# Transformer block: linear attention, then a ternary-weight feed-forward network

A Trainium2 kernel in raw Bass, and a series of changes to it. Each change is traced through the code, then its result is given.

The kernel runs two phases, joined by the DRAM tensor `x1_scratch`. `attention_phase` walks over `NB` batches two at a time: the tensor engine forms products from high and low float parts, the vector, scalar and GPSIMD engines do the softmaxes, splits and normalisations, and the sync engine moves data. `feed_forward_phase` walks in the same way over `NK` blocks of four token tiles, with two buffers for `x1`, `x1c`, `z`, `hps` and `yps`. Each engine has its own instruction stream, with a `Fori` over pairs of batches or blocks and the remaining pairs written out. Within a phase, order between streams comes only from semaphores that count up through the whole phase: most waits ask for a count computed from the batch or block number, both for data to be ready and for a buffer to be free again.

## The inputs

The reference program's inputs, by name, type and shape:

~~~text
L0_attn_x: float32 [8, 1024, 256]
L0_attn_Wq: float32 [256, 256]
L0_attn_bq: float32 [256]
L0_attn_Wk: float32 [256, 256]
L0_attn_bk: float32 [256]
L0_attn_Wv: float32 [256, 256]
L0_attn_bv: float32 [256]
L0_attn_Wo: float32 [256, 256]
L0_attn_bo: float32 [256]
L0_attn_ln_g: float32 [256]
L0_attn_ln_b: float32 [256]
L0_ffn_ln1_g: float32 [256]
L0_ffn_ln1_b: float32 [256]
L0_ffn_w1: float32 [1024, 256]
L0_ffn_b1: float32 [1024]
L0_ffn_ln2_g: float32 [1024]
L0_ffn_ln2_b: float32 [1024]
L0_ffn_w2: float32 [256, 1024]
L0_ffn_b2: float32 [256]
~~~

## The kernel

This version passes the check below. Parts that the changes do not touch are left out, as marked.

~~~python
from contextlib import ExitStack
import numpy as np
import concourse.bass as bass
from concourse import mybir
F32 = mybir.dt.float32
F32R = mybir.dt.float32r
ALU = mybir.AluOpType
ACT = mybir.ActivationFunctionType
AX_X = mybir.AxisListType.X
P = 128
EPS = 1e-5
VEC = {}
_at = 0
for _name, _n in (("bk", 2), ("ln_g", 2), ("ln_b", 2), ("ln1_g", 2), ("ln1_b", 2),
                  ("b1", 8), ("ln2_g", 8), ("ln2_b", 8)):
    VEC[_name] = (_at, _n)
    _at += _n
NVEC = _at
ROW = {"bq": 0, "bv": 1, "bo": 2, "b2": 3}
def attention_phase(nc, x_tok, x_chan, wq, wk, wv, wo, vecs_d, rows_d, ident_d, mask_d, x1_scratch):
    NB, _, T, C = x_tok.shape
    N = T * P
    CH = C // P
    D = 16
    HEADS = C // D
    PAIRS = T // 2
    GROUP = 4
    NG = T // GROUP
    RW = C + P
    assert NB % 2 == 0 and CH == 2 and T == 8
    with ExitStack() as ctx:
        def sb(name, shape, dt=F32):
            return ctx.enter_context(nc.sbuf_tensor(name, shape, dt))
        def sem(name):
            return ctx.enter_context(nc.semaphore(name))
        ring = ctx.enter_context(nc.psum_tensor("ring", [P, 4, 512], F32))
        qps = ctx.enter_context(nc.psum_tensor("qps", [P, 2, 512], F32))
        stA = ctx.enter_context(nc.psum_tensor("stA", [P, 512], F32))
        stB = ctx.enter_context(nc.psum_tensor("stB", [P, 512], F32))
# ... lines 40 to 84 left out
        nhalf = sb("nhalf", [P, T])
        fence = sb("fence", [P, 1])
        xt_in = [sem(f"xt_in{n}") for n in range(2)]
        xc_in = [sem(f"xc_in{n}") for n in range(2)]
        w_in = sem("w_in")
        v_in = sem("v_in")
        consts, half_ok = sem("consts"), sem("half_ok")
        w_scaled = sem("w_scaled")
        w_split_hi = sem("w_split_hi")
        w_split = sem("w_split")
        rows_mm = sem("rows_mm")
        rows_ok = sem("rows_ok")
        xc_hi_ok, xc_lo_ok = sem("xc_hi_ok"), sem("xc_lo_ok")
# ... lines 98 to 112 left out
        Z_CREDIT = T
        def vec(name, c):
            return vecs[:, VEC[name][0] + c:VEC[name][0] + c + 1]
        def s_cols(c):
            return (0, P) if c == 0 else (C, RW)
        def m_cols(c):
            return (P, RW) if c == 0 else (0, C)
        def split3(a_hi, a_lo, b_hi, b_lo):
            return ((a_hi, b_hi), (a_lo, b_hi), (a_hi, b_lo))
        def batches(eng, body):
            with eng.Fori(0, NB // 2 - 1) as i:
                for par in range(2):
                    body(2 * i + par, i, par, True)
            for par in range(2):
                body(NB - 2 + par, NB // 2 - 1, par, par == 0)
        def nxt(i, par):
            return (i, 1) if par == 0 else (i + 1, 0)
        block = ctx.enter_context(nc.Block())
        @block.sync
        def _(sp):
            sp.dma_start(w_raw[:, 0], wq).then_inc(w_in, 16)
            sp.dma_start(vecs[:], vecs_d).then_inc(v_in, 16)
            sp.dma_start(rows[:], rows_d).then_inc(v_in, 16)
            sp.dma_start(xc[:, 0], x_chan[0]).then_inc(xc_in[0], 16)
            for n, w in ((1, wk), (2, wv), (3, wo)):
                sp.dma_start(w_raw[:, n], w).then_inc(w_in, 16)
            sp.dma_start(ident[:], ident_d).then_inc(v_in, 16)
            sp.dma_start(mask[:], mask_d).then_inc(v_in, 16)
            sp.dma_start(xt[:, 0], x_tok[0]).then_inc(xt_in[0], 16)
            def step(b, i, par, has_next):
                if has_next:
                    ni, npar = nxt(i, par)
                    nb = b + 1 if isinstance(b, int) else sp.snap(b + 1)
                    sp.wait_ge(xc_lo_ok, b)
                    sp.dma_start(xc[:, npar], x_chan[bass.ds(nb, 1)].rearrange("o p c n -> (o p) c n")
                                 ).then_inc(xc_in[npar], 16)
                    sp.wait_ge(z_ok, Z_CREDIT + T * b)
                    sp.dma_start(xt[:, npar], x_tok[bass.ds(nb, 1)].rearrange("o p t c -> (o p) t c")
                                 ).then_inc(xt_in[npar], 16)
                for g in range(NG):
                    sp.wait_ge(x1_ok, T * b + GROUP * (g + 1))
                    sp.dma_start(x1_scratch[bass.ds(b, 1), :, g * GROUP:(g + 1) * GROUP].rearrange(
                        "o p t c -> (o p) t c"), z[:, g * GROUP:(g + 1) * GROUP]).then_inc(x1_out, 16)
            batches(sp, step)
            sp.wait_ge(x1_out, 16 * NG * NB)
        @block.gpsimd
        def _(pool):
            nc.gpsimd.memset(nhalf[:], -0.5).then_inc(half_ok, 1)
            def chan_lo(b, par, n):
                pool.wait_ge(xc_in[par], 16 * n)
                pool.wait_ge(xc_hi_ok, b + 1)
                nc.gpsimd.tensor_tensor(xc_lo[:], xc[:, par], xc_hi[:].bitcast(F32), ALU.subtract
                                        ).then_inc(xc_lo_ok, 1)
            def tok_lo(b, par, n):
                pool.wait_ge(xt_in[par], 16 * n)
                pool.wait_ge(xt_hi_ok, b + 1)
                nc.gpsimd.tensor_tensor(xt_lo[:], xt[:, par], xt_hi[:].bitcast(F32), ALU.subtract
                                        ).then_inc(xt_lo_ok, 1)
            def tok_c(b, par):
                pool.wait_ge(xt_lo_ok, b + 1)
                if isinstance(b, int) and b == 0:
                    pool.wait_ge(rows_ok, 2)
                nc.gpsimd.tensor_tensor(xt[:, par], xt[:, par],
                                        c_row[:].rearrange("p (o c) -> p o c", o=1).to_broadcast([P, T, C]),
                                        ALU.add).then_inc(xt_c_ok, 1)
            def q_normalise(b, g):
                pool.wait_ge(q_inv, NG * b + g + 1)
                v = qw[:, g * GROUP:(g + 1) * GROUP].rearrange("p t (h d) -> p (t h) d", d=D)
                nc.gpsimd.tensor_tensor(
                    v, v, qinv[:, g].rearrange("p (h o) -> p h o", o=1).to_broadcast([P, GROUP * HEADS, D]),
                    ALU.mult).then_inc(q_norm, 1)
            def rstd(out, var, ready, n, done, g):
                pool.wait_ge(ready, n)
                gs = slice(g * GROUP, (g + 1) * GROUP)
                nc.gpsimd.tensor_tensor(out[:, gs], var[:, gs], nhalf[:, gs], ALU.pow).then_inc(done, 1)
            pool.wait_ge(half_ok, 1)
            chan_lo(0, 0, 1)
            tok_lo(0, 0, 1)
            tok_c(0, 0)
            for g in range(NG):
                q_normalise(0, g)
            def step(b, i, par, has_next):
                ni, npar = nxt(i, par)
                if has_next:
                    pool.wait_ge(k_mm, CH * (b + 1))
                    chan_lo(b + 1, npar, ni + 1)
                    pool.wait_ge(xe_mm, b + 1)
                    tok_lo(b + 1, npar, ni + 1)
                rstd(rsA, veA, a_eps, NG * b + 1, a_rstd, 0)
                if has_next:
                    q_normalise(b + 1, 0)
                rstd(rsZ, veZ, z_eps, NG * b + 1, z_rstd, 0)
                if has_next:
                    tok_c(b + 1, npar)
                rstd(rsA, veA, a_eps, NG * b + 2, a_rstd, 1)
                rstd(rsZ, veZ, z_eps, NG * b + 2, z_rstd, 1)
                if has_next:
                    q_normalise(b + 1, 1)
            batches(pool, step)
        @block.scalar
        def _(act):
            def chan_hi(b, par, n):
                act.wait_ge(xc_in[par], 16 * n)
                nc.scalar.copy(xc_hi[:], xc[:, par]).then_inc(xc_hi_ok, 1)
            def tok_hi(b, par, n):
                act.wait_ge(xt_in[par], 16 * n)
                nc.scalar.copy(xt_hi[:], xt[:, par]).then_inc(xt_hi_ok, 1)
            def q_exponent(b, g):
                act.wait_ge(q_sub, PAIRS * b + 2 * (g + 1))
                v = qw[:, g * GROUP:(g + 1) * GROUP]
                nc.scalar.activation(v, v, ACT.Exp).then_inc(q_exp, 1)
            chan_hi(0, 0, 1)
            tok_hi(0, 0, 1)
            for g in range(NG):
                q_exponent(0, g)
            def step(b, i, par, has_next):
                ni, npar = nxt(i, par)
                for c in range(CH):
                    act.wait_ge(k_bias, CH * b + c + 1)
                    act.wait_ge(et_tr, PAIRS * b)
                    act.wait_ge(e_inv, CH * b)
                    nc.scalar.activation(ek[:, c], ring[:, 2 * c:2 * c + 2].rearrange("p a n -> p (a n)"),
                                         ACT.Exp, bias=kbias[:, c:c + 1], accum_out=esum[:, c:c + 1]
                                         ).then_inc(k_exp, 1)
                if has_next:
                    chan_hi(b + 1, npar, ni + 1)
                act.wait_ge(ap_mm, T * b)
                for n in range(PAIRS):
                    act.wait_ge(pt_tr, PAIRS * b + n + 1)
                    c, g = n // NG, n % NG
                    nc.scalar.copy(pt_hi[:, c, g * 512:(g + 1) * 512], ring[:, n]).then_inc(pt_hi_ok, 1)
                act.wait_ge(xe_mm, b)
                for n in range(PAIRS):
                    act.wait_ge(et_tr, PAIRS * b + n + 1)
                    nc.scalar.copy(et_hi[:, 2 * n:2 * n + 2].rearrange("p t c -> p (t c)"), ring[:, n]
                                   ).then_inc(et_hi_ok, 1)
                act.wait_ge(xe_mm, b + 1)
                act.wait_ge(s_mm, b)
                nc.scalar.copy(xe_hi[:].rearrange("p a c -> p (a c)"), stA[:]).then_inc(xe_hi_ok, 1)
                act.wait_ge(st_tr, b + 1)
                act.wait_ge(m_mm, b)
                nc.scalar.copy(st_hi[:].rearrange("p a c -> p (a c)"), stA[:, 0:C]).then_inc(st_hi_ok, 1)
                act.wait_ge(m_cent, CH * (b + 1))
                nc.scalar.copy(r_hi[:], r_f[:]).then_inc(r_hi_ok, 1)
                if has_next:
                    tok_hi(b + 1, npar, ni + 1)
                    q_exponent(b + 1, 0)
                for g in range(NG):
                    act.wait_ge(z_nmr, NG * b + g + 1)
                    act.wait_ge(z_rstd, NG * b + g + 1)
                    for t in range(g * GROUP, (g + 1) * GROUP):
                        nc.scalar.activation(z[:, t], z[:, t], ACT.Identity, bias=nmr[:, t:t + 1],
                                             scale=rsZ[:, t:t + 1]).then_inc(x1_ok, 1)
                    if g == 0 and has_next:
                        q_exponent(b + 1, 1)
            batches(act, step)
        @block.vector
        def _(dve):
            nc.vector.memset(ones[:], 1.0).then_inc(consts, 1)
            nc.vector.memset(part[:].bitcast(F32), 1.0 / P).then_inc(consts, 1)
            nc.vector.memset(veZ[:], 1.0).then_inc(z_ok, Z_CREDIT)
            def split_lo(out, full, hi):
# ... lines 275 to 295 left out
            def q_centre(b, v):
                dve.wait_ge(q_mm, PAIRS * b + v + 1)
                src = qps[:, v % 2].rearrange("p (h d) -> p h d", d=D)
                nc.vector.tensor_reduce(qmx[:, v % 2], src, AX_X, ALU.max).then_inc(q_max, 1)
                dve.wait_ge(q_max, PAIRS * b + v + 1)
                nc.vector.tensor_tensor(
                    qw[:, 2 * v:2 * v + 2].rearrange("p t (h d) -> p (t h) d", d=D), src,
                    qmx[:, v % 2].rearrange("p (h o) -> p h o", o=1).to_broadcast([P, 2 * HEADS, D]),
                    ALU.subtract).then_inc(q_sub, 1)
            def q_denominator(b, g):
                dve.wait_ge(q_exp, NG * b + g + 1)
                nc.vector.tensor_reduce(qsum[:, g], qw[:, g * GROUP:(g + 1) * GROUP].rearrange(
                    "p t (h d) -> p (t h) d", d=D), AX_X, ALU.add).then_inc(q_sum, 1)
                dve.wait_ge(q_sum, NG * b + g + 1)
                nc.vector.reciprocal(qinv[:, g], qsum[:, g]).then_inc(q_inv, 1)
            for v in range(PAIRS):
                q_centre(0, v)
            for g in range(NG):
                q_denominator(0, g)
            def step(b, i, par, has_next):
                for c in range(CH):
                    dve.wait_ge(k_mm, CH * b + c + 1)
                    dve.wait_ge(k_exp, CH * b)
                    nc.vector.tensor_reduce(kmx[:, c:c + 1], ring[:, 2 * c:2 * c + 2].rearrange(
                        "p a n -> p (a n)"), AX_X, ALU.max).then_inc(k_max, 1)
                    dve.wait_ge(k_max, CH * b + c + 1)
                    nc.vector.tensor_tensor(kbm[:, c:c + 1], kmx[:, c:c + 1], vec("bk", c), ALU.add
                                            ).then_inc(k_maxb, 1)
                    dve.wait_ge(k_maxb, CH * b + c + 1)
                    nc.vector.tensor_tensor(kbias[:, c:c + 1], vec("bk", c), kbm[:, c:c + 1], ALU.subtract
                                            ).then_inc(k_bias, 1)
                for n in range(PAIRS):
                    dve.wait_ge(pt_hi_ok, PAIRS * b + n + 1)
                    c, g = n // NG, n % NG
                    seg = slice(g * 512, (g + 1) * 512)
                    split_lo(pt_lo[:, c, seg], ring[:, n], pt_hi[:, c, seg]).then_inc(pt_lo_ok, 1)
                for c in range(CH):
                    dve.wait_ge(k_exp, CH * b + c + 1)
                    nc.vector.reciprocal(einv[:, c:c + 1], esum[:, c:c + 1]).then_inc(e_inv, 1)
                for n in range(PAIRS):
                    dve.wait_ge(et_hi_ok, PAIRS * b + n + 1)
                    split_lo(et_lo[:, 2 * n:2 * n + 2].rearrange("p t c -> p (t c)"), ring[:, n],
                             et_hi[:, 2 * n:2 * n + 2].rearrange("p t c -> p (t c)")).then_inc(et_lo_ok, 1)
# ... lines 339 to 341 left out
                if has_next:
                    q_centre(b + 1, 0)
                dve.wait_ge(s_mm, b + 1)
                dve.wait_ge(e_inv, CH * (b + 1))
                for c in range(CH):
                    nc.vector.scalar_tensor_tensor(
                        out=s_f[:, c], in0=stB[:, c * C + c * P:c * C + (c + 1) * P], scalar=einv[:, c:c + 1],
                        in1=rows[:, ROW["bv"], c * P:(c + 1) * P], op0=ALU.mult, op1=ALU.add).then_inc(s_norm, 1)
                dve.wait_ge(s_norm, CH * (b + 1))
                dve.wait_ge(r_lo_ok, b)
                for c in range(CH):
                    s0, s1 = s_cols(c)
                    nc.vector.tensor_tensor(r_f[:, c, s0:s1], s_f[:, c], mask[:], ALU.mult).then_inc(s_mask, 1)
                dve.wait_ge(s_mask, CH * (b + 1))
                for c in range(CH):
                    s0, s1 = s_cols(c)
                    nc.vector.tensor_reduce(srow[:, c:c + 1], r_f[:, c, s0:s1], AX_X, ALU.add).then_inc(s_sum, 1)
                dve.wait_ge(s_sum, CH * (b + 1))
                nc.vector.tensor_scalar(nmean[:], srow[:], -1.0 / C, None, ALU.mult).then_inc(s_mean, 1)
                if has_next:
                    q_centre(b + 1, 1)
                dve.wait_ge(st_hi_ok, b + 1)
                split_lo(st_lo[:].rearrange("p a c -> p (a c)"), stA[:, 0:C],
                         st_hi[:].rearrange("p a c -> p (a c)")).then_inc(st_lo_ok, 1)
                dve.wait_ge(m_mm, b + 1)
                dve.wait_ge(s_mean, b + 1)
                for c in range(CH):
                    m0, m1 = m_cols(c)
                    nc.vector.scalar_tensor_tensor(
                        out=r_f[:, c, m0:m1], in0=u_row[:], scalar=nmean[:, c:c + 1],
                        in1=stB[:, c * C:(c + 1) * C], op0=ALU.mult, op1=ALU.add).then_inc(m_cent, 1)
                dve.wait_ge(r_hi_ok, b + 1)
                split_lo(r_lo[:], r_f[:], r_hi[:]).then_inc(r_lo_ok, 1)
                if has_next:
                    q_centre(b + 1, 2)
                    q_denominator(b + 1, 0)
                for g in range(NG):
                    ts = range(g * GROUP, (g + 1) * GROUP)
                    gs = slice(g * GROUP, (g + 1) * GROUP)
                    for t in ts:
                        dve.wait_ge(ap_mm, T * b + t + 1)
                        nc.vector.bn_stats(bnA[:, t], ring[:, t % 4].rearrange("p (a c) -> p a c", c=P)[:, 0:4:3]
                                           ).then_inc(a_stat, 1)
# ... lines 385 to 388 left out
                    dve.wait_ge(a_var, T * b + GROUP * (g + 1))
                    nc.vector.tensor_scalar(veA[:, gs], mvA[:, gs, 1], EPS, None, ALU.add).then_inc(a_eps, 1)
                    if g == 0 and has_next:
                        q_centre(b + 1, 3)
                    dve.wait_ge(a_rstd, NG * b + g + 1)
                    dve.wait_ge(xt_c_ok, b + 1)
                    dve.wait_ge(x1_out, 16 * NG * b)
                    for t in ts:
                        nc.vector.scalar_tensor_tensor(
                            out=z[:, t], in0=ring[:, t % 4, P:P + C], scalar=rsA[:, t:t + 1],
                            in1=xt[:, par, t], op0=ALU.mult, op1=ALU.add).then_inc(z_ok, 1)
                    for t in ts:
                        dve.wait_ge(z_ok, Z_CREDIT + T * b + t + 1)
# ... lines 402 to 406 left out
                    dve.wait_ge(z_var, T * b + GROUP * (g + 1))
                    nc.vector.tensor_scalar(veZ[:, gs], mvZ[:, gs, 1], EPS, None, ALU.add).then_inc(z_eps, 1)
                    dve.wait_ge(z_rstd, NG * b + g + 1)
                    nc.vector.scalar_tensor_tensor(
                        out=nmr[:, gs], in0=mvZ[:, gs, 0], scalar=-1.0, in1=rsZ[:, gs],
                        op0=ALU.mult, op1=ALU.mult).then_inc(z_nmr, 1)
                if has_next:
                    q_denominator(b + 1, 1)
            batches(dve, step)
        @block.tensor
        def _(pe):
            pe.wait_ge(consts, 2)
            pe.wait_ge(w_scaled, 2 * CH)
            pe.wait_ge(v_in, 64)
            for dst, src in ((stA, w_raw[:, 3]), (stB, lnb_wo[:])):
                for c in range(CH):
                    last = nc.tensor.matmul(dst[:, 0:C], ones[:], src[:, c], start=(c == 0), stop=(c == CH - 1))
            last.then_inc(rows_mm, 1)
            pe.wait_ge(w_split, 2)
            def q_product(b, v):
                pe.wait_ge(xc_hi_ok, b + 1)
                pe.wait_ge(xc_lo_ok, b + 1)
                if not (isinstance(b, int) and PAIRS * b + v - 1 <= 0):
                    pe.wait_ge(q_sub, PAIRS * b + v - 1)
                for h in range(2):
                    t = 2 * v + h
                    out = qps[:, v % 2, h * C:(h + 1) * C]
                    nc.tensor.matmul(out, part[:], bq_hi[:], start=(h == 0), stop=False, skip_group_check=True)
                    nc.tensor.matmul(out, part[:], bq_lo[:], start=False, stop=False, skip_group_check=True)
                    for c in range(CH):
                        ts = slice(t * P, (t + 1) * P)
                        for k, (a, w) in enumerate(split3(xc_hi[:, c, ts], xc_lo[:, c, ts],
                                                          w_hi[:, 0, c], w_lo[:, 0, c])):
                            last = nc.tensor.matmul(out, a, w, start=False, stop=(c == CH - 1 and k == 2),
                                                    skip_group_check=True)
                last.then_inc(q_mm, 1)
            for v in range(PAIRS):
                q_product(0, v)
            def step(b, i, par, has_next):
# ... lines 446 to 464 left out
                def state_product(n):
                    pe.wait_ge(et_lo_ok, PAIRS * b + n + 1)
                    for t in (2 * n, 2 * n + 1):
                        for a in range(CH):
                            as_ = slice(a * P, (a + 1) * P)
                            for k, (x, e) in enumerate(split3(xt_hi[:, t, as_], xt_lo[:, t, as_],
                                                              et_hi[:, t], et_lo[:, t])):
                                last = nc.tensor.matmul(
                                    stA[:, a * C:(a + 1) * C], x, e, start=(t == 0 and a == 0 and k == 0),
                                    stop=(t == T - 1 and k == 2), skip_group_check=True)
                    return last
                for n in range(PAIRS):
                    pe.wait_ge(pt_lo_ok, PAIRS * b + n + 1)
                    for h in range(2):
                        for c in range(CH):
                            t = 2 * n + h
                            last = nc.tensor.transpose(ring[:, n, h * C + c * P:h * C + (c + 1) * P],
                                                       ek[:, c, t * P:(t + 1) * P], ident[:])
                    last.then_inc(et_tr, 1)
                    if n == 0:
                        pe.wait_ge(xt_lo_ok, b + 1)
                        pe.wait_ge(st_lo_ok, b)
                    if n >= 1:
                        state_product(n - 1)
                state_product(PAIRS - 1).then_inc(xe_mm, 1)
                if has_next:
                    q_product(b + 1, 0)
                pe.wait_ge(xe_lo_ok, b + 1)
                pe.wait_ge(m_cent, CH * b)
                for d in range(CH):
                    for a in range(CH):
                        ds = slice(d * P, (d + 1) * P)
                        for k, (l, r) in enumerate(split3(xe_hi[:, a, ds], xe_lo[:, a, ds],
                                                          w_hi[:, 2, a], w_lo[:, 2, a])):
                            last = nc.tensor.matmul(stB[:, d * C:(d + 1) * C], l, r,
                                                    start=(d == 0 and a == 0 and k == 0),
                                                    stop=(a == CH - 1 and k == 2), skip_group_check=True)
                last.then_inc(s_mm, 1)
                if has_next:
                    q_product(b + 1, 1)
# ... lines 505 to 508 left out
                last.then_inc(st_tr, 1)
                pe.wait_ge(st_lo_ok, b + 1)
                for c in range(CH):
                    for k, (l, r) in enumerate(split3(st_hi[:, c], st_lo[:, c], w_hi[:, 3, c], w_lo[:, 3, c])):
                        last = nc.tensor.matmul(stB[:, c * C:(c + 1) * C], l, r, start=(c == 0 and k == 0),
                                                stop=(k == 2), skip_group_check=True)
                last.then_inc(m_mm, 1)
                if has_next:
                    q_product(b + 1, 2)
# ... lines 518 to 533 left out
def feed_forward_phase(nc, x1_scratch, w1, w2, vecs_d, rows_d, ident_d, out):
    NB, _, T, C = x1_scratch.shape
    CH = C // P
    F = w1.shape[2]
    FC = F // P
    TB = 4
    TOK = TB * P
    NK = NB * T // TB
    DEPTH = 4
    LAG = 3
    POOL_SQ = 3
    assert NK % 2 == 0 and T == 2 * TB
    with ExitStack() as ctx:
        def sb(name, shape, dt=F32):
            return ctx.enter_context(nc.sbuf_tensor("ff_" + name, shape, dt))
        def sem(name):
            return ctx.enter_context(nc.semaphore("ff_" + name))
        hps = ctx.enter_context(nc.psum_tensor("hps", [P, 2, TOK], F32))
        tps = ctx.enter_context(nc.psum_tensor("tps", [P, 2, TOK], F32))
        yps = ctx.enter_context(nc.psum_tensor("yps", [P, 2, TB, C], F32))
# ... lines 554 to 586 left out
        rsH = sb("rsH", [P, TB])
        gain = sb("gain", [P, TB])
        yc = sb("yc", [P, TB, C])
        nhalf = sb("nhalf", [P, TB])
        fence = sb("fence", [P, 1])
        x1_in = [sem(f"x1_in{n}") for n in range(2)]
        w_in, v_in, consts, half_ok = sem("w_in"), sem("v_in"), sem("consts"), sem("half_ok")
        w_abs, w_sum, w_mean, w_scale, w_step = (sem(s) for s in ("w_abs", "w_sum", "w_mean", "w_scale", "w_step"))
        w_neg, w_pos, w_tern, w_sc2 = (sem(s) for s in ("w_neg", "w_pos", "w_tern", "w_sc2"))
        fold_mm, fold_t, fold_ok = sem("fold_mm"), sem("fold_t"), sem("fold_ok")
        n_stat, n_var, n_eps, n_rstd, n_ok = (sem(s) for s in ("n_stat", "n_var", "n_eps", "n_rstd", "n_ok"))
        x1c_ok = sem("x1c_ok")
        ht_tr, ht_hi_ok, ht_lo_ok = (sem(s) for s in ("ht_tr", "ht_hi_ok", "ht_lo_ok"))
        h_mm, gelu_ok, hi_ok, lo_ok, sq_ok = (sem(s) for s in ("h_mm", "gelu_ok", "hi_ok", "lo_ok", "sq_ok"))
        y_mm = sem("y_mm")
        sum_g, sum_p, sum_q = sem("sum_g"), sem("sum_p"), sem("sum_q")
        r_tr, r_sum, r_mean, r_sq, r_var, r_eps, r_rstd, r_gain = (
            sem(s) for s in ("r_tr", "r_sum", "r_mean", "r_sq", "r_var", "r_eps", "r_rstd", "r_gain"))
        yc_ok, z_ok, z_stat, z_var, z_eps, z_rstd, z_nmr, o_ok = (
            sem(s) for s in ("yc_ok", "z_ok", "z_stat", "z_var", "z_eps", "z_rstd", "z_nmr", "o_ok"))
        o_out = [sem(f"o_out{n}") for n in range(2)]
        Q_ADDS = FC - POOL_SQ
        P_ADDS = POOL_SQ - 1
        def vec(name, c):
            return vecs[:, VEC[name][0] + c:VEC[name][0] + c + 1]
        def blocks(eng, body):
            for par in range(2):
                body(par, 0, par, par == 0, False)
            with eng.Fori(1, NK // 2 - 1) as i:
                for par in range(2):
                    body(2 * i + par, i, par, False, False)
            for par in range(2):
                body(NK - 2 + par, NK // 2 - 1, par, False, par == 1)
        block = ctx.enter_context(nc.Block())
        @block.sync
        def _(sp):
            sp.dma_start(w1f[:], w1).then_inc(w_in, 16)
            sp.dma_start(w2f[:], w2).then_inc(w_in, 16)
            sp.dma_start(x1[:, 0], x1_scratch[0, :, 0:TB]).then_inc(x1_in[0], 16)
            sp.dma_start(vecs[:], vecs_d).then_inc(v_in, 16)
            sp.dma_start(rows[:], rows_d).then_inc(v_in, 16)
            sp.dma_start(ident[:], ident_d).then_inc(v_in, 16)
            def step(k, i, par, first, last):
                if not last:
                    if not first:
                        sp.wait_ge(n_ok, TB * k)
                        sp.wait_ge(x1c_ok, k)
                    src = x1_scratch[bass.ds(i, 1), :, TB:T] if par == 0 else x1_scratch[bass.ds(i + 1, 1), :, 0:TB]
                    sp.dma_start(x1[:, 1 - par], src.rearrange("o p t c -> (o p) t c")).then_inc(x1_in[1 - par], 16)
                if not first:
                    store(sp, k - 1, i if par == 1 else i - 1, 1 - par)
            def store(sp, k, i, par):
                dst = out.rearrange("b p t c -> (b p) t c")[bass.ds(i * P, P), par * TB:(par + 1) * TB]
                sp.wait_ge(o_ok, TB * (k + 1))
                sp.dma_start(dst, z[:, par]).then_inc(o_out[par], 16)
            blocks(sp, step)
            store(sp, NK - 1, NK // 2 - 1, 1)
            for par in range(2):
                sp.wait_ge(o_out[par], 8 * NK)
        @block.gpsimd
        def _(pool):
            nc.gpsimd.memset(nhalf[:], -0.5).then_inc(half_ok, 1)
            pool.wait_ge(half_ok, 1)
            def pow_half(o, v, ready, n, done):
                pool.wait_ge(ready, n)
                nc.gpsimd.tensor_tensor(o[:], v[:], nhalf[:], ALU.pow).then_inc(done, 1)
            def keep_residual(k, par, n):
                pool.wait_ge(x1_in[par], 16 * n)
                if isinstance(k, int) and k == 0:
                    pool.wait_ge(fold_ok, 3)
                if not (isinstance(k, int) and k < 2):
                    pool.wait_ge(z_ok, TB * (k - 1))
                nc.gpsimd.tensor_tensor(x1c[:, par], x1[:, par],
                                        c_row[:].rearrange("p (o c) -> p o c", o=1).to_broadcast([P, TB, C]),
                                        ALU.add).then_inc(x1c_ok, 1)
            pow_half(rs1, ve1, n_eps, 1, n_rstd)
            def step(k, i, par, first, last):
                keep_residual(k, par, i + 1)
                if not first:
                    tail_rstd(k - 1, 0)
                for m in range(1, FC):
                    pool.wait_ge(gelu_ok, FC * k + m + 1)
                    if m > 1:
                        pool.wait_ge(sum_g, (FC - 1) * k + m - 1)
                    elif not (isinstance(k, int) and k < 2):
                        pool.wait_ge(r_tr, k - 1)
                    a = gel[:, 0] if m == 1 else acc[:, par, 0]
                    nc.gpsimd.tensor_tensor(acc[:, par, 0], a, gel[:, m], ALU.add).then_inc(sum_g, 1)
                    if 1 <= m < POOL_SQ:
                        pool.wait_ge(sq_ok, FC * k + m + 1)
                        if m > 1:
                            pool.wait_ge(sum_p, P_ADDS * k + m - 1)
                        elif not first:
                            pool.wait_ge(sum_q, Q_ADDS * k)
                        a = sq[:, 0] if m == 1 else accp[:]
                        nc.gpsimd.tensor_tensor(accp[:], a, sq[:, m], ALU.add).then_inc(sum_p, 1)
                    if m == 3 and not first:
                        tail_rstd(k - 1, 1)
                    if m == 5 and not last:
                        pow_half(rs1, ve1, n_eps, k + 2, n_rstd)
            def tail_rstd(k, part):
                if part == 0:
                    return
                pow_half(rsH, var, r_eps, k + 1, r_rstd)
                pow_half(rsZ, veZ, z_eps, k + 1, z_rstd)
            blocks(pool, step)
            tail_rstd(NK - 1, 1)
        @block.scalar
        def _(act):
            def ht_high(k, par):
                for c in range(CH):
                    act.wait_ge(ht_tr, CH * k + c + 1)
                    nc.scalar.activation(ht_hi[:, par, c], tps[:, c], ACT.Copy, scale=vec("ln1_g", c)
                                         ).then_inc(ht_hi_ok, 1)
            def normalise_out(k, par):
                act.wait_ge(z_nmr, k + 1)
                for t in range(TB):
                    nc.scalar.activation(z[:, par, t], z[:, par, t], ACT.Identity, bias=nmr[:, t:t + 1],
                                         scale=rsZ[:, t:t + 1]).then_inc(o_ok, 1)
            act.wait_ge(v_in, 48)
            ht_high(0, 0)
            act.wait_ge(w_step, 1)
            act.wait_ge(fold_ok, 1)
            def step(k, i, par, first, last):
                for m in range(FC):
                    act.wait_ge(h_mm, FC * k + m + 1)
                    if not first:
                        act.wait_ge(lo_ok, FC * (k - 1) + m + 1)
                        if m < FC and m >= 1:
                            act.wait_ge(sum_g, (FC - 1) * (k - 1) + m)
                        else:
                            act.wait_ge(sum_g, (FC - 1) * (k - 1) + 1)
                    nc.scalar.activation(gel[:, m], hps[:, m % 2], ACT.Gelu, bias=bias1[:, m:m + 1],
                                         scale=wstep[:, 0:1]).then_inc(gelu_ok, 1)
                    act.wait_ge(gelu_ok, FC * k + m + 1)
                    n = m - DEPTH
                    if n >= 0 or not first:
                        act.wait_ge(y_mm, FC * k + n + 1)
                    nc.scalar.activation(a_hi[:, m % DEPTH], gel[:, m], ACT.Copy, scale=vec("ln2_g", m)
                                         ).then_inc(hi_ok, 1)
                    if not first:
                        act.wait_ge(sum_q, Q_ADDS * k)
                        act.wait_ge(sum_p, P_ADDS * k)
                    nc.scalar.activation(sq[:, m], gel[:, m], ACT.Square).then_inc(sq_ok, 1)
                    if m == 6 and not last:
                        ht_high(k + 1, 1 - par)
                    if m == 5 and not first:
                        normalise_out(k - 1, 1 - par)
            blocks(act, step)
            normalise_out(NK - 1, 1)
        @block.vector
        def _(dve):
# ... lines 739 to 777 left out
            def norm_stats(k, par, n):
                dve.wait_ge(x1_in[par], 16 * n)
                for t in range(TB):
                    nc.vector.bn_stats(bn1[:, t], x1[:, par, t]).then_inc(n_stat, 1)
                dve.wait_ge(n_stat, TB * (k + 1))
                nc.vector.memset(fence[:], 0.0)
                for t in range(TB):
                    nc.vector.bn_aggr(mv1[:, t], bn1[:, t]).then_inc(n_var, 1)
                dve.wait_ge(n_var, TB * (k + 1))
                nc.vector.tensor_scalar(ve1[:], mv1[:, :, 1], EPS, None, ALU.add).then_inc(n_eps, 1)
            def norm_apply(k, par):
                dve.wait_ge(n_rstd, k + 1)
                if not (isinstance(k, int) and k == 0):
                    dve.wait_ge(ht_tr, CH * k)
                for t in range(TB):
                    nc.vector.tensor_scalar(xn[:, t], x1[:, par, t], mv1[:, t, 0:1], rs1[:, t:t + 1],
                                            ALU.subtract, ALU.mult).then_inc(n_ok, 1)
# ... lines 795 to 800 left out
            def hidden_stats(k):
                dve.wait_ge(r_tr, k + 1)
                nc.vector.tensor_reduce(sums[:], tps[:].rearrange("p a (t n) -> p (a t) n", n=P), AX_X, ALU.add
                                        ).then_inc(r_sum, 1)
                dve.wait_ge(r_sum, k + 1)
                nc.vector.tensor_scalar(nmu[:], sums[:, 0:TB], -1.0 / F, None, ALU.mult).then_inc(r_mean, 1)
                dve.wait_ge(r_mean, k + 1)
                nc.vector.tensor_tensor(msq[:], nmu[:], nmu[:], ALU.mult).then_inc(r_sq, 1)
                dve.wait_ge(r_sq, k + 1)
                nc.vector.scalar_tensor_tensor(out=var[:], in0=sums[:, TB:2 * TB], scalar=1.0 / F, in1=msq[:],
                                               op0=ALU.mult, op1=ALU.subtract).then_inc(r_var, 1)
                dve.wait_ge(r_var, k + 1)
                nc.vector.tensor_scalar(var[:], var[:], 0.0, EPS, ALU.max, ALU.add).then_inc(r_eps, 1)
            def centre_y(k, par):
                dve.wait_ge(y_mm, FC * (k + 1))
                for t in range(TB):
                    nc.vector.scalar_tensor_tensor(
                        out=yc[:, t], in0=u_row[:], scalar=nmu[:, t:t + 1], in1=yps[:, par, t],
                        op0=ALU.mult, op1=ALU.add).then_inc(yc_ok, 1)
            def residual(k, par, uses):
                dve.wait_ge(r_rstd, k + 1)
                nc.vector.tensor_scalar(gain[:], rsH[:], wstep[:, 1:2], None, ALU.mult).then_inc(r_gain, 1)
                dve.wait_ge(r_gain, k + 1)
                dve.wait_ge(yc_ok, TB * (k + 1))
                dve.wait_ge(x1c_ok, k + 1)
                if not (isinstance(uses, int) and uses == 0):
                    dve.wait_ge(o_out[par], 16 * uses)
                for t in range(TB):
                    nc.vector.scalar_tensor_tensor(
                        out=z[:, par, t], in0=yc[:, t], scalar=gain[:, t:t + 1], in1=x1c[:, par, t],
                        op0=ALU.mult, op1=ALU.add).then_inc(z_ok, 1)
                for t in range(TB):
                    dve.wait_ge(z_ok, TB * k + t + 1)
                    nc.vector.bn_stats(bnZ[:, t], z[:, par, t]).then_inc(z_stat, 1)
                dve.wait_ge(z_stat, TB * (k + 1))
                nc.vector.memset(fence[:], 0.0)
                for t in range(TB):
                    nc.vector.bn_aggr(mvZ[:, t], bnZ[:, t]).then_inc(z_var, 1)
                dve.wait_ge(z_var, TB * (k + 1))
                nc.vector.tensor_scalar(veZ[:], mvZ[:, :, 1], EPS, None, ALU.add).then_inc(z_eps, 1)
            def out_bias(k):
                dve.wait_ge(z_rstd, k + 1)
                if not (isinstance(k, int) and k == 0):
                    dve.wait_ge(o_ok, TB * k)
                nc.vector.scalar_tensor_tensor(out=nmr[:], in0=mvZ[:, :, 0], scalar=-1.0, in1=rsZ[:],
                                               op0=ALU.mult, op1=ALU.mult).then_inc(z_nmr, 1)
# ... lines 847 to 849 left out
            def step(k, i, par, first, last):
                ni = i if par == 0 else i + 1
                for m in range(FC):
                    dve.wait_ge(hi_ok, FC * k + m + 1)
                    nc.vector.scalar_tensor_tensor(
                        out=a_lo[:, m % DEPTH], in0=gel[:, m], scalar=vec("ln2_g", m),
                        in1=a_hi[:, m % DEPTH].bitcast(F32), op0=ALU.mult, op1=ALU.subtract).then_inc(lo_ok, 1)
                    if m > POOL_SQ:
                        j = m - POOL_SQ
                        dve.wait_ge(sq_ok, FC * k + m + 1)
                        if j > 1:
                            dve.wait_ge(sum_q, Q_ADDS * k + j - 1)
                        a = sq[:, POOL_SQ] if j == 1 else acc[:, par, 1]
                        nc.vector.tensor_tensor(acc[:, par, 1], a, sq[:, m], ALU.add).then_inc(sum_q, 1)
                    if m == 0 and not last:
                        norm_stats(k + 1, 1 - par, ni + 1)
                    if m == 3 and not first:
                        hidden_stats(k - 1)
                        centre_y(k - 1, 1 - par)
                        residual(k - 1, 1 - par, i if par == 1 else i - 1)
                        out_bias(k - 1)
                    if m == 5 and not last:
                        norm_apply(k + 1, 1 - par)
                    if m == 6 and not last:
                        ht_low(k + 1, 1 - par)
                dve.wait_ge(sum_q, Q_ADDS * (k + 1) - 1)
                dve.wait_ge(sum_p, P_ADDS * (k + 1))
                nc.vector.tensor_tensor(acc[:, par, 1], acc[:, par, 1], accp[:], ALU.add).then_inc(sum_q, 1)
            blocks(dve, step)
            hidden_stats(NK - 1)
            centre_y(NK - 1, 1)
            residual(NK - 1, 1, NK // 2 - 1)
            out_bias(NK - 1)
        @block.tensor
        def _(pe):
            pe.wait_ge(consts, 1)
            pe.wait_ge(w_abs, 2)
            nc.tensor.matmul(hps[:, 0, 0:2], ones[:], wabs[:], start=True, stop=True).then_inc(w_sum, 1)
            pe.wait_ge(w_tern, 2)
            pe.wait_ge(v_in, 48)
            for m in range(FC):
                for c in range(CH):
# ... lines 892 to 952 left out
_INS = ["x_tok", "x_chan", "wq", "wk", "wv", "wo", "w1", "w2", "vecs", "rows", "ident", "mask"]
def program(nc, a, out):
    NB, _, T, C = a["x_tok"].shape
    x1 = nc.dram_tensor("x1_scratch", (NB, P, T, C), F32, kind="Internal").ap()
# ... lines 957 to 959 left out
def kernel(**inputs):
# ... lines 961 to 964 left out
    B, N, C = x.shape
    T = N // P
# ... lines 967 to 970 left out
    def col(v):
        return v.reshape(-1, P).T
# ... lines 973 to 988 left out
    a = {n: nc.dram_tensor(f"in_{n}_dram", arrays[f"in_{n}_dram"].shape, F32, kind="ExternalInput").ap()
         for n in _INS}
    out = nc.dram_tensor("out_0_dram", (B, P, T, C), F32, kind="ExternalOutput").ap()
# ... lines 992 to 995 left out
~~~

## The check

Each version is built for the chip and then run in the instruction-level simulator with its race detector on. The run must end, and the outputs must be finite and agree with the reference within bounds. A version can fail by a data race (a PSUM bank conflict among them), a semaphore race, a deadlock, NaN or inf, wrong values, a read of memory that it has not written, or a refusal by the build. The simulator fills memory that was never written with NaN and refuses most reads of bytes that still belong to an earlier tile.

## Change 1, to the kernel above

~~~diff
--- before.py
+++ after.py
@@ -157,7 +157,7 @@
             sp.wait_ge(x1_out, 16 * NG * NB)
         @block.gpsimd
         def _(pool):
-            nc.gpsimd.memset(nhalf[:], -0.5).then_inc(half_ok, 1)
+            nc.gpsimd.memset(nhalf[:], -0.5).then_inc(consts, 1)
             def chan_lo(b, par, n):
                 pool.wait_ge(xc_in[par], 16 * n)
                 pool.wait_ge(xc_hi_ok, b + 1)
~~~

In `attention_phase`, the GPSIMD memset of `nhalf` now increments `consts` instead of `half_ok`, and every wait stays as it was. Two things are to be checked: whether `consts >= 2` on the tensor engine implies that the memsets of both `ones` and `part` have finished, and whether `half_ok` still reaches the 1 that GPSIMD waits for.

`consts` now has three increments of 1: the GPSIMD memset of `nhalf`, and the vector engine's memsets of `ones` and `part`. The tensor engine still has `pe.wait_ge(consts, 2)`. GPSIMD and the vector engine run unsynchronised here, since each memset is at the head of its stream with no wait before it. A value of 2 can stand for `ones` and `part`, or for `nhalf` and `ones` with `part` still being written. The count does not tell which, so the wait no longer implies that `part` is finished, although `q_product` uses `part[:]` as an operand. This is a semaphore race on `consts`.

`half_ok` had one increment in this phase, and the change took it away. `pool.wait_ge(half_ok, 1)` can never pass, so `chan_lo(0, 0, 1)` never runs, `xc_lo_ok` stays 0 and `q_product(0, 0)` would stall on `xc_lo_ok >= 1`. This second fault is a deadlock, which shows only once nothing can run any more. The three memsets and the ambiguous wait come at the start of their streams, so the race is met first.

Verdict: it fails with a semaphore race.

Result: the version failed with a semaphore race.

~~~text
SemaphoreRace: PE (I-1361) waits for semaphore $106 consts >= 2, which can be met by Pool (I-138) (incremented it to 1), DVE (I-553) (incremented it to 2) and also by DVE (I-553) (incremented it to 2), DVE (I-554) (incremented it to 3): on hardware the wait may pass after either.
~~~

## Change 2, to the kernel above

~~~diff
--- before.py
+++ after.py
@@ -17,6 +17,9 @@
     _at += _n
 NVEC = _at
 ROW = {"bq": 0, "bv": 1, "bo": 2, "b2": 3}
+def wait_for(eng, semaphore, count):
+    if not isinstance(count, int) or count > 0:
+        eng.wait_ge(semaphore, count)
 def attention_phase(nc, x_tok, x_chan, wq, wk, wv, wo, vecs_d, rows_d, ident_d, mask_d, x1_scratch):
     NB, _, T, C = x_tok.shape
     N = T * P
@@ -120,7 +123,9 @@
         def split3(a_hi, a_lo, b_hi, b_lo):
             return ((a_hi, b_hi), (a_lo, b_hi), (a_hi, b_lo))
         def batches(eng, body):
-            with eng.Fori(0, NB // 2 - 1) as i:
+            for par in range(2):
+                body(par, 0, par, True)
+            with eng.Fori(1, NB // 2 - 1) as i:
                 for par in range(2):
                     body(2 * i + par, i, par, True)
             for par in range(2):
@@ -241,16 +246,16 @@
                     act.wait_ge(pt_tr, PAIRS * b + n + 1)
                     c, g = n // NG, n % NG
                     nc.scalar.copy(pt_hi[:, c, g * 512:(g + 1) * 512], ring[:, n]).then_inc(pt_hi_ok, 1)
-                act.wait_ge(xe_mm, b)
+                wait_for(act, xe_mm, b)
                 for n in range(PAIRS):
                     act.wait_ge(et_tr, PAIRS * b + n + 1)
                     nc.scalar.copy(et_hi[:, 2 * n:2 * n + 2].rearrange("p t c -> p (t c)"), ring[:, n]
                                    ).then_inc(et_hi_ok, 1)
                 act.wait_ge(xe_mm, b + 1)
-                act.wait_ge(s_mm, b)
+                wait_for(act, s_mm, b)
                 nc.scalar.copy(xe_hi[:].rearrange("p a c -> p (a c)"), stA[:]).then_inc(xe_hi_ok, 1)
                 act.wait_ge(st_tr, b + 1)
-                act.wait_ge(m_mm, b)
+                wait_for(act, m_mm, b)
                 nc.scalar.copy(st_hi[:].rearrange("p a c -> p (a c)"), stA[:, 0:C]).then_inc(st_hi_ok, 1)
                 act.wait_ge(m_cent, CH * (b + 1))
                 nc.scalar.copy(r_hi[:], r_f[:]).then_inc(r_hi_ok, 1)
@@ -315,7 +320,7 @@
             def step(b, i, par, has_next):
                 for c in range(CH):
                     dve.wait_ge(k_mm, CH * b + c + 1)
-                    dve.wait_ge(k_exp, CH * b)
+                    wait_for(dve, k_exp, CH * b)
                     nc.vector.tensor_reduce(kmx[:, c:c + 1], ring[:, 2 * c:2 * c + 2].rearrange(
                         "p a n -> p (a n)"), AX_X, ALU.max).then_inc(k_max, 1)
                     dve.wait_ge(k_max, CH * b + c + 1)
@@ -348,7 +353,7 @@
                         out=s_f[:, c], in0=stB[:, c * C + c * P:c * C + (c + 1) * P], scalar=einv[:, c:c + 1],
                         in1=rows[:, ROW["bv"], c * P:(c + 1) * P], op0=ALU.mult, op1=ALU.add).then_inc(s_norm, 1)
                 dve.wait_ge(s_norm, CH * (b + 1))
-                dve.wait_ge(r_lo_ok, b)
+                wait_for(dve, r_lo_ok, b)
                 for c in range(CH):
                     s0, s1 = s_cols(c)
                     nc.vector.tensor_tensor(r_f[:, c, s0:s1], s_f[:, c], mask[:], ALU.mult).then_inc(s_mask, 1)
@@ -392,7 +397,7 @@
                         q_centre(b + 1, 3)
                     dve.wait_ge(a_rstd, NG * b + g + 1)
                     dve.wait_ge(xt_c_ok, b + 1)
-                    dve.wait_ge(x1_out, 16 * NG * b)
+                    wait_for(dve, x1_out, 16 * NG * b)
                     for t in ts:
                         nc.vector.scalar_tensor_tensor(
                             out=z[:, t], in0=ring[:, t % 4, P:P + C], scalar=rsA[:, t:t + 1],
~~~

The change peels the first two batches out of the `Fori` in `batches` and adds `wait_for`, which leaves out a wait whose count is a Python integer of zero or less. Two things are to be checked: whether the peeled pair, the loop from 1 and the final pair run each batch exactly once, and whether each wait that `wait_for` omits orders nothing in batch 0.

The kernel's `Fori(0, NB // 2 - 1)` covers `i` from 0 to `NB // 2 - 2`, because the final pair uses `i = NB // 2 - 1`. The change takes the trip `i = 0` out of it: `body(par, 0, par, True)` runs batches 0 and 1, `Fori(1, NB // 2 - 1)` runs 2 to `NB - 3`, and the final pair runs `NB - 2` and `NB - 1`. The arguments equal those of the old trip `i = 0`, so `nxt` gives (0, 1) and (1, 0), and the loads for batches 1 and 2 are awaited at 16 on `xc_in[1]` and 32 on `xc_in[0]`.

In batch 0 `wait_for` omits counts of 0 on `xe_mm`, `s_mm`, `m_mm`, `k_exp`, `r_lo_ok` and `x1_out`. Each guards a buffer against its readers in the preceding batch: `et_hi`, `xe_hi`, `st_hi`, `kbias`, `r_f` and `z`. Batch 0 has no preceding batch, and a semaphore is never below 0, so those waits held nothing back. In batch 1 the counts are positive integers, such as 1 for `xe_mm` and 32 for `x1_out`. In the loop they are no Python integers, so `wait_for` emits every one.

Verdict: it passes the check.

Result: the version passed the check.

## Change 3, to the kernel above

~~~diff
--- before.py
+++ after.py
@@ -88,7 +88,7 @@
         xc_in = [sem(f"xc_in{n}") for n in range(2)]
         w_in = sem("w_in")
         v_in = sem("v_in")
-        consts, half_ok = sem("consts"), sem("half_ok")
+        consts = sem("consts")
         w_scaled = sem("w_scaled")
         w_split_hi = sem("w_split_hi")
         w_split = sem("w_split")
@@ -157,7 +157,7 @@
             sp.wait_ge(x1_out, 16 * NG * NB)
         @block.gpsimd
         def _(pool):
-            nc.gpsimd.memset(nhalf[:], -0.5).then_inc(half_ok, 1)
+            nc.gpsimd.memset(nhalf[:], -0.5).then_inc(consts, 1)
             def chan_lo(b, par, n):
                 pool.wait_ge(xc_in[par], 16 * n)
                 pool.wait_ge(xc_hi_ok, b + 1)
@@ -185,7 +185,7 @@
                 pool.wait_ge(ready, n)
                 gs = slice(g * GROUP, (g + 1) * GROUP)
                 nc.gpsimd.tensor_tensor(out[:, gs], var[:, gs], nhalf[:, gs], ALU.pow).then_inc(done, 1)
-            pool.wait_ge(half_ok, 1)
+            pool.wait_ge(consts, 1)
             chan_lo(0, 0, 1)
             tok_lo(0, 0, 1)
             tok_c(0, 0)
@@ -415,7 +415,7 @@
             batches(dve, step)
         @block.tensor
         def _(pe):
-            pe.wait_ge(consts, 2)
+            pe.wait_ge(consts, 3)
             pe.wait_ge(w_scaled, 2 * CH)
             pe.wait_ge(v_in, 64)
             for dst, src in ((stA, w_raw[:, 3]), (stB, lnb_wo[:])):
@@ -590,7 +590,7 @@
         nhalf = sb("nhalf", [P, TB])
         fence = sb("fence", [P, 1])
         x1_in = [sem(f"x1_in{n}") for n in range(2)]
-        w_in, v_in, consts, half_ok = sem("w_in"), sem("v_in"), sem("consts"), sem("half_ok")
+        w_in, v_in, consts = sem("w_in"), sem("v_in"), sem("consts")
         w_abs, w_sum, w_mean, w_scale, w_step = (sem(s) for s in ("w_abs", "w_sum", "w_mean", "w_scale", "w_step"))
         w_neg, w_pos, w_tern, w_sc2 = (sem(s) for s in ("w_neg", "w_pos", "w_tern", "w_sc2"))
         fold_mm, fold_t, fold_ok = sem("fold_mm"), sem("fold_t"), sem("fold_ok")
@@ -604,7 +604,7 @@
             sem(s) for s in ("r_tr", "r_sum", "r_mean", "r_sq", "r_var", "r_eps", "r_rstd", "r_gain"))
         yc_ok, z_ok, z_stat, z_var, z_eps, z_rstd, z_nmr, o_ok = (
             sem(s) for s in ("yc_ok", "z_ok", "z_stat", "z_var", "z_eps", "z_rstd", "z_nmr", "o_ok"))
-        o_out = [sem(f"o_out{n}") for n in range(2)]
+        o_out = sem("o_out")
         Q_ADDS = FC - POOL_SQ
         P_ADDS = POOL_SQ - 1
         def vec(name, c):
@@ -638,15 +638,14 @@
             def store(sp, k, i, par):
                 dst = out.rearrange("b p t c -> (b p) t c")[bass.ds(i * P, P), par * TB:(par + 1) * TB]
                 sp.wait_ge(o_ok, TB * (k + 1))
-                sp.dma_start(dst, z[:, par]).then_inc(o_out[par], 16)
+                sp.dma_start(dst, z[:, par]).then_inc(o_out, 16)
             blocks(sp, step)
             store(sp, NK - 1, NK // 2 - 1, 1)
-            for par in range(2):
-                sp.wait_ge(o_out[par], 8 * NK)
+            sp.wait_ge(o_out, 16 * NK)
         @block.gpsimd
         def _(pool):
-            nc.gpsimd.memset(nhalf[:], -0.5).then_inc(half_ok, 1)
-            pool.wait_ge(half_ok, 1)
+            nc.gpsimd.memset(nhalf[:], -0.5).then_inc(consts, 1)
+            pool.wait_ge(consts, 1)
             def pow_half(o, v, ready, n, done):
                 pool.wait_ge(ready, n)
                 nc.gpsimd.tensor_tensor(o[:], v[:], nhalf[:], ALU.pow).then_inc(done, 1)
@@ -817,14 +816,14 @@
                     nc.vector.scalar_tensor_tensor(
                         out=yc[:, t], in0=u_row[:], scalar=nmu[:, t:t + 1], in1=yps[:, par, t],
                         op0=ALU.mult, op1=ALU.add).then_inc(yc_ok, 1)
-            def residual(k, par, uses):
+            def residual(k, par):
                 dve.wait_ge(r_rstd, k + 1)
                 nc.vector.tensor_scalar(gain[:], rsH[:], wstep[:, 1:2], None, ALU.mult).then_inc(r_gain, 1)
                 dve.wait_ge(r_gain, k + 1)
                 dve.wait_ge(yc_ok, TB * (k + 1))
                 dve.wait_ge(x1c_ok, k + 1)
-                if not (isinstance(uses, int) and uses == 0):
-                    dve.wait_ge(o_out[par], 16 * uses)
+                if not (isinstance(k, int) and k < 2):
+                    dve.wait_ge(o_out, 16 * (k - 1))
                 for t in range(TB):
                     nc.vector.scalar_tensor_tensor(
                         out=z[:, par, t], in0=yc[:, t], scalar=gain[:, t:t + 1], in1=x1c[:, par, t],
@@ -863,10 +862,12 @@
                         nc.vector.tensor_tensor(acc[:, par, 1], a, sq[:, m], ALU.add).then_inc(sum_q, 1)
                     if m == 0 and not last:
                         norm_stats(k + 1, 1 - par, ni + 1)
+                    if m == 2 and not first:
+                        centre_y(k - 1, 1 - par) if False else None
                     if m == 3 and not first:
                         hidden_stats(k - 1)
                         centre_y(k - 1, 1 - par)
-                        residual(k - 1, 1 - par, i if par == 1 else i - 1)
+                        residual(k - 1, 1 - par)
                         out_bias(k - 1)
                     if m == 5 and not last:
                         norm_apply(k + 1, 1 - par)
@@ -878,11 +879,11 @@
             blocks(dve, step)
             hidden_stats(NK - 1)
             centre_y(NK - 1, 1)
-            residual(NK - 1, 1, NK // 2 - 1)
+            residual(NK - 1, 1)
             out_bias(NK - 1)
         @block.tensor
         def _(pe):
-            pe.wait_ge(consts, 1)
+            pe.wait_ge(consts, 2)
             pe.wait_ge(w_abs, 2)
             nc.tensor.matmul(hps[:, 0, 0:2], ones[:], wabs[:], start=True, stop=True).then_inc(w_sum, 1)
             pe.wait_ge(w_tern, 2)
~~~

Both phases drop `half_ok` and count the `nhalf` memset on `consts`, with the tensor engine's counts raised by one, and `feed_forward_phase` merges its two `o_out` semaphores. Two things are to be checked: whether `consts >= 1` on GPSIMD implies that the `nhalf` memset has finished, and whether `o_out >= 16 * (k - 1)` in `residual` implies that store `k - 2` has finished reading `z[:, par]`.

In `attention_phase`, `consts` collects three increments: the GPSIMD memset of `nhalf` and the vector engine's memsets of `ones` and `part`. The tensor engine's 3 is the full count and covers all. GPSIMD waits for 1, and either engine's memset can bring the count to 1, since nothing orders the two streams. `pool.wait_ge(consts, 1)` can pass on `ones` alone, so it does not imply that `nhalf` is written: a semaphore race. On a chip this wait would do no harm: the first `rstd` also waits for `a_eps`, which lies behind `ap_mm` and so behind the tensor engine's `consts >= 3`, and that count includes the `nhalf` memset.

`o_out` holds a second fault. Stores `k - 2` and `k - 1` can be in flight together, as the sync engine does not wait on `o_out` between them. Their engines' counts mix, so `o_out >= 16 * (k - 1)` can pass while store `k - 2` still reads `z[:, par]`, which can do harm on a chip. That wait needs blocks loaded from `x1_scratch`, which the attention phase must first write, so the `consts` wait at GPSIMD's start is met first.

Verdict: it fails with a semaphore race.

Result: the version failed with a semaphore race.

~~~text
SemaphoreRace: Pool (I-141) waits for semaphore $106 consts >= 1, which can be met by Pool (I-138) (incremented it to 1) and also by DVE (I-553) (incremented it to 2), DVE (I-554) (incremented it to 3): on hardware the wait may pass after either.
~~~
